# A change to a kernel

A Trainium2 kernel in Tile. Each change is traced through the code before it is run; then its result is given, and at the end why.

## The inputs

The reference program's inputs, by name, type and shape:

~~~text
L0_attn_hidden_states: float32 [8, 512, 256]
L0_attn_attention_mask: float32 [4, 256]
L0_attn_rel_embeddings: float32 [128, 256]
L0_attn_Wq: float32 [256, 256]
L0_attn_bq: float32 [256]
L0_attn_Wk: float32 [256, 256]
L0_attn_bk: float32 [256]
L0_attn_Wv: float32 [256, 256]
L0_attn_bv: float32 [256]
L0_attn_Wo: float32 [256, 256]
L0_attn_bo: float32 [256]
L0_attn_ln_scale: float32 [256]
L0_attn_ln_bias: float32 [256]
L0_ffn_W1: float32 [1024, 256]
L0_ffn_b1: float32 [1024]
L0_ffn_W2: float32 [256, 1024]
L0_ffn_b2: float32 [256]
L0_ffn_scale: float32 []
L1_attn_Wqkv: float32 [768, 256]
L1_attn_bqkv: float32 [768]
L1_attn_Wproj: float32 [256, 256]
L1_attn_bproj: float32 [256]
L1_ffn_router_weight: float32 [32, 256]
L1_ffn_router_bias: float32 [32]
L1_ffn_gate_w: float32 [32, 128, 256]
L1_ffn_up_w: float32 [32, 128, 256]
L1_ffn_down_w: float32 [32, 256, 128]
L1_ffn_shared_gate_w: float32 [256, 256]
L1_ffn_shared_up_w: float32 [256, 256]
L1_ffn_shared_down_w: float32 [256, 256]
~~~

## The kernel

This version passes the check below. Parts that the changes do not touch are left out, as marked.

~~~python
from collections import deque
from contextlib import ExitStack
from functools import partial
import numpy as np
import concourse.bass as bass
import concourse.tile as tile
from concourse import mybir
from concourse._compat import with_exitstack
from concourse.masks import make_identity
F32 = mybir.dt.float32
I32 = mybir.dt.int32
U32 = mybir.dt.uint32
AF = mybir.ActivationFunctionType
ALU = mybir.AluOpType
AX = mybir.AxisListType
PSUM = bass.MemoryType.PSUM
DRAM = bass.MemoryType.DRAM
P = 128
B, S, H = 8, 512, 256
NT = S // P
# ... lines 21 to 28 stand in the diff
NE = 32
TOPK = 4
ROUTE_SCALE = 2.5
LOW = -3.0e38
NTOK = B * S
NB = B * NT
NS = NTOK * TOPK // P + NE
ROW = 264
def _batch_norm_stats(nc, pool, tiles, eps, mhalf):
    n = len(tiles)
    mv = pool.tile([P, n, 2], F32, tag=f"mv{n}", name="mv")
    for i, t in enumerate(tiles):
        st = pool.tile([P, 6], F32, tag="bnst", name="st", bufs=4)
        nc.vector.bn_stats(st, t)
        nc.vector.bn_aggr(mv[:, i, :], st)
    var = pool.tile([P, n], F32, tag=f"var{n}", name="var")
    nc.vector.tensor_scalar(var, mv[:, :, 1], eps, None, ALU.add)
# ... lines 46 to 48 left out
def _normalize(nc, out, x, mv, rstd, i):
    nc.vector.tensor_scalar(out, x, mv[:, i, 0:1], rstd[:, i : i + 1], ALU.subtract, ALU.mult)
class _Evacuate:
    def __init__(self, nc, pattern="av"):
        self.nc, self.pattern, self.n = nc, pattern, 0
    def __call__(self, out, in_):
        on = self.pattern[self.n % len(self.pattern)]
        self.n += 1
        if on == "a":
            self.nc.scalar.copy(out, in_)
        else:
            self.nc.vector.tensor_copy(out, in_)
def _transpose_rows(nc, psum, evac, outT, tiles, ident):
    n = len(tiles)
    for k in range(NK):
        pt = psum.tile([P, S], F32, tag="misc", name="pt")
        for i, t in enumerate(tiles):
            nc.tensor.transpose(pt[:, i * P : (i + 1) * P], t[:, k * P : (k + 1) * P], ident)
        evac(outT[:, k, :], pt[:, : n * P])
def _l0_attention(nc, tc, a, x, ident, mhalf):
# ... lines 69 to 133 stand in the diff
                    _normalize(nc, xn[:, t, :], x[b][:, t, :], mv, rstd, t)
            def turn(k):
                pt = ps_m.tile([P, S], F32, tag="misc", name="pt")
# ... lines 137 to 155 stand in the diff
                    nc.tensor.matmul(
                        pv[:, :H], xnT[:, k, t * P : (t + 1) * P], wv[:, k, :], start=k == 0, stop=k == NK - 1
                    )
                nc.vector.tensor_tensor(
                    v[:, t, :, :HD],
                    pv[:, :H].rearrange("p (h d) -> p h d", d=HD),
# ... lines 162 to 277 stand in the diff
            def norm():
                mv, rstd = _batch_norm_stats(nc, sb, [xn[:, t, :] for t in range(NT)], 1e-7, mhalf)
                for t in range(NT):
                    _normalize(nc, xn[:, t, :], xn[:, t, :], mv, rstd, t)
                    nc.gpsimd.tensor_tensor(xn[:, t, :], xn[:, t, :], rows["ln_scale"], ALU.mult)
# ... lines 283 to 357 stand in the diff
        wp = pool("f_w", 1)
        sb = pool("f_sb", 2)
        ps_h = pool("f_psh", 3, space=PSUM)
        ps_o = pool("f_pso", 2, space=PSUM)
        ps_m = pool("f_psm", 3, space=PSUM)
        evac = _Evacuate(nc)
        w1 = wp.tile([P, NK, FF], F32, tag="w1", name="w1")
        w2 = wp.tile([P, NF, H], F32, tag="w2", name="w2")
        nc.sync.dma_start(w1, a["w1T"].rearrange("(k p) m -> p k m", p=P))
        nc.sync.dma_start(w2, a["w2T"].rearrange("(k p) m -> p k m", p=P))
        b1 = wp.tile([P, NF], F32, tag="b1", name="b1")
        nc.scalar.dma_start(b1, a["b1_col"])
        b2 = wp.tile([P, H], F32, tag="b2", name="b2")
        nc.scalar.dma_start(b2, a["b2"].partition_broadcast(P))
        scale = wp.tile([P, 1], F32, tag="scale", name="scale")
        nc.scalar.dma_start(scale, a["lora_scale"].partition_broadcast(P))
# ... lines 374 to 377 left out
        own = wp.tile([16, 4], F32, tag="own", name="own")
        nc.scalar.dma_start(own, a["own"])
        empty = wp.tile([P, ROW], F32, tag="empty", name="empty")
        nc.gpsimd.memset(empty, 0.0)
        fill = nc.sync.dma_start(
            rows.rearrange("(s p) c -> p s c", p=P), empty.unsqueeze(1).to_broadcast([P, NS, ROW])
# ... lines 384 to 386 left out
        with nc.allow_non_contiguous_dma(reason="a column of rows"):
            numbers = nc.sync.dma_start(
                rows.rearrange("(s p) c -> p s c", p=P)[:, :, H : H + 1].bitcast(I32), spare.unsqueeze(2)
            )
        few = []
        for n in range(2):
# ... lines 393 to 396 left out
            for t in tiles.values():
                nc.gpsimd.memset(t, 0.0)
            few.append(tiles)
        for b in range(B):
            ev1, ev2, gather1, gather2 = few[b % 2].values()
            mv, rstd = _batch_norm_stats(nc, sb, [x[b][:, t, :] for t in range(NT)], 1e-5, mhalf)
            xn = sb.tile([P, NT, H], F32, tag="xn", name="xn")
            for t in range(NT):
                _normalize(nc, xn[:, t, :], x[b][:, t, :], mv, rstd, t)
            xnT = sb.tile([P, NK, S], F32, tag="xnT", name="xnT")
            _transpose_rows(nc, ps_m, evac, xnT, [xn[:, t, :] for t in range(NT)], ident)
            pe1 = ps_m.tile([P, S], F32, tag="misc", name="pe1")
            nc.tensor.matmul(pe1[:4, :H], pick1, xn[:, 0, :], start=True, stop=True)
            nc.vector.scalar_tensor_tensor(
                ev1[:4],
                pe1[:4, :H].unsqueeze(1).to_broadcast([4, 4, H]),
                scale[:4],
                own[:4].unsqueeze(2).to_broadcast([4, 4, H]),
                ALU.mult,
                ALU.mult,
            )
            pe2 = ps_m.tile([P, S], F32, tag="misc", name="pe2")
            for r in range(4):
                nc.tensor.matmul(
                    pe2[:16, :64],
                    pick2[:, r, :],
                    xn[:, 0, :].rearrange("p (a r) -> p r a", r=4)[:, r, :],
# ... lines 424 to 426 left out
            nc.vector.scalar_tensor_tensor(
                ev2[:16],
                pe2[:16, :64].unsqueeze(1).to_broadcast([16, 4, 64]),
                scale[:16],
                own.unsqueeze(2).to_broadcast([16, 4, 64]),
                ALU.mult,
                ALU.mult,
# ... lines 434 to 436 left out
            nc.gpsimd.tensor_copy(odd2[:, :, 12:16], xnT[:, :, 10:17:2])
            pt = ps_m.tile([P, S], F32, tag="misc", name="ptl")
            for k in range(NK):
                nc.tensor.matmul(pt[:4, :], xnT[:, k, 2:9:2], xnT[:, k, :], start=k == 0, stop=k == NK - 1)
# ... lines 441 to 443 left out
            for f in range(NF):
                fs = slice(f * P, (f + 1) * P)
                ph = ps_h.tile([P, S], F32, tag="psh", name="ph")
                for k in range(NK):
                    nc.tensor.matmul(ph, w1[:, k, fs], xnT[:, k, :], start=k == 0, stop=False)
                nc.tensor.matmul(ph, ev1f[:, fs], gather1, start=False, stop=True)
                nc.scalar.activation(hT[:, f, :], ph, AF.Gelu, bias=b1[:, f : f + 1])
            pu = ps_m.tile([P, S], F32, tag="misc", name="pu")
# ... lines 452 to 461 left out
            for t in range(NT):
                ts = slice(t * P, (t + 1) * P)
                po = ps_o.tile([P, S], F32, tag="pso", name="po")
                for f in range(NF):
                    nc.tensor.matmul(po[:, :H], hT[:, f, ts], w2[:, f, :], start=f == 0, stop=False)
                nc.tensor.matmul(
                    po[:, :H], gather2[:, ts], ev2.rearrange("p i a -> p (i a)"), start=False, stop=True
                )
                nc.gpsimd.tensor_tensor(x[b][:, t, :], x[b][:, t, :], b2, ALU.add)
                nc.vector.tensor_tensor(x[b][:, t, :], x[b][:, t, :], po[:, :H], ALU.add)
        return fill, numbers
def _l1_attention(nc, tc, a, x, ident, mhalf):
    seen = [4] * 4 + [8] * 4
    with ExitStack() as ctx:
        pool = lambda name, bufs, **kw: ctx.enter_context(tc.tile_pool(name=name, bufs=bufs, **kw))
        wp = pool("b_w", 1)
        sb = pool("b_sb", 2)
        ps_q = pool("b_psq", 4, space=PSUM)
        ps_m = pool("b_psm", 3, space=PSUM)
        evac = _Evacuate(nc, "a")
# ... lines 482 to 487 left out
        nc.scalar.dma_start(bqkv, a["bqkv"].partition_broadcast(P))
        nc.scalar.dma_start(bproj, a["bproj"].partition_broadcast(P))
        def tokens(t):
            mv, rstd = _batch_norm_stats(nc, sb, [x[n][:, t, :] for n in range(B)], 1e-5, mhalf)
            qkv = sb.tile([P, B, 3 * H], F32, tag="qkv", name="qkv")
            for n in range(B):
                xl = sb.tile([P, H], F32, tag="xl", name="xl", bufs=3)
                _normalize(nc, xl, x[n][:, t, :], mv, rstd, n)
                xlT = sb.tile([P, NK, P], F32, tag="xlT", name="xlT", bufs=3)
                pt = ps_m.tile([P, S], F32, tag="misc", name="pt")
# ... lines 498 to 500 left out
                for c0, c1 in ((0, 2 * H), (2 * H, 3 * H)):
                    pq = ps_q.tile([P, S], F32, tag="psq", name="pq")
# ... lines 503 to 508 left out
        def mix(t, qkv):
            sc = sb.tile([P, B, 8, NH], F32, tag="sc", name="sc")
            for n in range(B):
                m = seen[n]
                prod = sb.tile([P, 8, H], F32, tag="prod", name="prod")
# ... lines 514 to 526 left out
            for n0, m in ((0, 4), (4, 8)):
# ... lines 528 to 534 left out
                total = sb.tile([P, 4, NH], F32, tag="total", name="total")
                nc.vector.tensor_reduce(total, s.rearrange("p n m h -> p n h m"), AX.X, ALU.add)
                rec = sb.tile([P, 4, NH], F32, tag="rec", name="rec")
# ... lines 538 to 540 left out
            for n in range(B):
                m = seen[n]
                prod = sb.tile([P, 8, H], F32, tag="prodv", name="prodv")
# ... lines 544 to 553 left out
                pt = ps_m.tile([P, S], F32, tag="misc", name="pt2")
# ... lines 555 to 557 left out
                pp = ps_m.tile([P, S], F32, tag="misc", name="pp")
# ... lines 559 to 568 left out
def _l1_ffn(nc, tc, a, x, out, ident, mhalf, rows, results, filled):
    with ExitStack() as ctx:
        pool = lambda name, bufs, **kw: ctx.enter_context(tc.tile_pool(name=name, bufs=bufs, **kw))
        wp = pool("m_w", 1)
        sb = pool("m_sb", 2)
        ps_g = pool("m_psg", 4, space=PSUM)
        ps_o = pool("m_pso", 2, space=PSUM)
        ps_m = pool("m_psm", 2, space=PSUM)
        evac = _Evacuate(nc)
# ... lines 578 to 583 left out
        rb, before = consts["router_bias"], consts["before"]
        dest = wp.tile([P, NB, TOPK], I32, tag="dest", name="dest")
        nc.sync.dma_start(dest, a["dest"])
        earlier = wp.tile([P, P], F32, tag="earlier", name="earlier")
        nc.sync.dma_start(earlier, a["earlier"])
        ones = wp.tile([P, P], F32, tag="ones", name="ones")
# ... lines 590 to 596 left out
        def route(b):
            mv, rstd = _batch_norm_stats(nc, sb, [x[b][:, t, :] for t in range(NT)], 1e-5, mhalf)
            xn = [payload[NT * b + t] for t in range(NT)]
# ... lines 600 to 604 left out
            pl = ps_m.tile([P, NT, NE], F32, tag="misc", name="pl")
# ... lines 606 to 610 left out
            scores = sb.tile([P, NT, NE], F32, tag="scores", name="scores")
# ... lines 612 to 623 left out
            same = sb.tile([P, NT, 4, 4], F32, tag="same", name="same")
# ... lines 625 to 657 left out
            total = sb.tile([P, NT], F32, tag="total", name="total")
# ... lines 659 to 664 left out
        for half in range(2):
# ... lines 666 to 673 left out
        def hidden(b, half):
            gate, up, _ = shared[half]
# ... lines 676 to 685 left out
        def add_shared(b, hids):
            for t in range(NT):
                po = ps_o.tile([P, S], F32, tag="pso", name="po")
# ... lines 689 to 701 left out
        def placed():
            n = wp.tile([P, NE], F32, tag="n", name="n")
            pn = ps_m.tile([P, S], F32, tag="misc", name="pn")
            nc.tensor.matmul(pn[:, :NE], ones, past[:, NB, :], start=True, stop=True)
            nc.vector.tensor_copy(n, pn[:, :NE])
            wide = wp.tile([P, NE, NE], F32, tag="wide", name="wide")
# ... lines 708 to 725 left out
            half = NB // 2
            for h in range(2):
                ts = slice(h * half, (h + 1) * half)
                pk = ps_m.tile([P, S], F32, tag="misc", name="pk")
# ... lines 730 to 741 left out
            slot = wp.tile([P, NB, TOPK], I32, tag="slot", name="slot")
            nc.vector.tensor_scalar(slot, top[:, :, :TOPK], 1.0, None, ALU.subtract)
            ws = wp.tile([P, TOPK, NB], F32, tag="ws", name="ws")
            for k in range(TOPK):
                eq = sb.tile([P, NB, NE], F32, tag="eq", name="eq")
                nc.vector.tensor_tensor(eq, key, top[:, :, k : k + 1].to_broadcast([P, NB, NE]), ALU.is_equal)
                nc.vector.tensor_tensor(eq, eq, wt, ALU.mult)
                nc.vector.tensor_reduce(ws[:, k, :], eq, AX.X, ALU.add)
            far = wp.tile([P, NS, NE], F32, tag="far", name="far")
            nc.vector.tensor_tensor(
                far,
                consts["tiles"].unsqueeze(2).to_broadcast([P, NS, NE]),
                behind.unsqueeze(1).to_broadcast([P, NS, NE]),
# ... lines 755 to 757 left out
            nc.vector.tensor_reduce(expert, far, AX.X, ALU.add)
# ... lines 759 to 761 left out
        slot, ws, expert = placed()
        scattered = {"rows": [], "results": []}
        def after(ins, others):
            info = mybir.DependencyInfo(mybir.DependencyClass.Sync, mybir.DependencyReason.DATA)
            for o in others:
                tc.add_manual_dep(ins.ins, o.ins.name, info, reason="rows of DRAM")
        def disjoint(ins, group):
# ... lines 769 to 772 left out
            scattered[group].append(ins)
        for k in range(TOPK):
            for t in range(NB):
# ... lines 776 to 778 left out
                disjoint(
                    nc.gpsimd.indirect_dma_start(
                        rows,
                        bass.IndirectOffsetOnAxis(ap=slot[:, t, k : k + 1].bitcast(U32), axis=0),
# ... lines 783 to 788 left out
        def fetch(s):
            w = sb.tile([P, 3 * H], F32, tag="w", name="w", bufs=6)
            e = nc.sync.value_load(expert[0:1, s : s + 1], min_val=0, max_val=NE - 1)
            nc.sync.dma_start(w, a["experts"][bass.ds(e, 1)].rearrange("e p c -> (e p) c"))
            r = sb.tile([P, ROW], F32, tag="r", name="r", bufs=8)
# ... lines 794 to 796 left out
        def spread(r):
            pt = ps_m.tile([P, S], F32, tag="misc", name="ptr")
            for k in range(NK):
                nc.tensor.transpose(pt[:, k * P : (k + 1) * P], r[:, k * P : (k + 1) * P], ident)
            rT = sb.tile([P, H], F32, tag="rT", name="rT", bufs=3)
            nc.vector.tensor_copy(rT, pt[:, :H])
            return rT
        def expert_hidden(w, rT):
# ... lines 805 to 814 left out
            act = sb.tile([P, P], F32, tag="acte", name="acte", bufs=3)
            nc.scalar.activation(act, pg[:, :P], AF.Silu)
            hid = sb.tile([P, P], F32, tag="hide", name="hide", bufs=3)
            nc.vector.tensor_tensor(hid, act, pg[:, P : 2 * P], ALU.mult)
            return hid
        def send(w, r, hid):
            po = ps_o.tile([P, S], F32, tag="pso", name="poe")
            nc.tensor.matmul(po[:, :H], hid, w[:, 2 * H :], start=True, stop=True)
            y = sb.tile([P, H], F32, tag="y", name="y", bufs=4)
            nc.scalar.activation(y, po[:, :H], AF.Copy, scale=r[:, H + 1 : H + 2])
            disjoint(
                nc.gpsimd.indirect_dma_start(
                    results,
                    bass.IndirectOffsetOnAxis(ap=r[:, H : H + 1].bitcast(U32), axis=0),
# ... lines 829 to 835 left out
        with tc.manual_schedule():
            tiles = {s: fetch(s) for s in range(AHEAD)}
            turned = {s: spread(tiles[s][1]) for s in range(2)}
            hid = expert_hidden(tiles[0][0], turned.pop(0))
            for s in range(NS):
                if s + AHEAD < NS:
                    tiles[s + AHEAD] = fetch(s + AHEAD)
                if s + 2 < NS:
                    turned[s + 2] = spread(tiles[s + 2][1])
                ahead = expert_hidden(tiles[s + 1][0], turned.pop(s + 1)) if s + 1 < NS else None
                send(*tiles.pop(s), hid)
                hid = ahead
        for b in range(B):
            for t in range(NT):
                i = NT * b + t
                z = sb.tile([P, TOPK, H], F32, tag="z", name="z", bufs=3)
# ... lines 852 to 856 left out
                nc.gpsimd.tensor_tensor(z[:, 3, :], z[:, 3, :], z[:, 2, :], ALU.add)
                for k in (0, 1, 3):
                    nc.vector.tensor_tensor(x[b][:, t, :], x[b][:, t, :], z[:, k, :], ALU.add)
            nc.sync.dma_start(out[b].rearrange("(t p) c -> p t c", p=P), x[b])
@with_exitstack
def decoder_kernel(ctx: ExitStack, tc: tile.TileContext, a: dict, out: bass.AP):
    nc = tc.nc
    keep = ctx.enter_context(tc.tile_pool(name="keep", bufs=1))
    x = []
    for b in range(B):
        t = keep.tile([P, NT, H], F32, tag=f"x{b}", name=f"x{b}")
        nc.sync.dma_start(t, a["x"][b].rearrange("(t p) c -> p t c", p=P))
        x.append(t)
    ident = keep.tile([P, P], F32, tag="ident", name="ident")
    make_identity(nc, ident)
    mhalf = keep.tile([P, 8], F32, tag="mhalf", name="mhalf")
    nc.gpsimd.memset(mhalf, -0.5)
    dram = ctx.enter_context(tc.tile_pool(name="sorted", bufs=1, space=DRAM))
    rows = dram.tile([NS * P, ROW], F32, tag="rows", name="rows")
    results = dram.tile([(NTOK * TOPK + NS * P), H], F32, tag="results", name="results")
    _l0_attention(nc, tc, a, x, ident, mhalf)
    filled = _l0_ffn(nc, tc, a, x, ident, mhalf, rows)
    _l1_attention(nc, tc, a, x, ident, mhalf)
    _l1_ffn(nc, tc, a, x, out, ident, mhalf, rows, results, filled)
def _buckets(r):
    d = np.abs(r)
    d = np.where(d < 32, 31, d)
# ... lines 884 to 900 stand in the diff
    pick2 = np.zeros((P, 4, 16), np.float32)
    for q in range(4):
        pick2[9 + 2 * i, q, 4 * q + i] = 1.0
    own = np.tile(np.eye(4, dtype=np.float32), (4, 1))
# ... lines 905 to 912 stand in the diff
        "before": before,
        "lower": np.tril(np.ones((NE, NE), np.float32), -1),
        "starts": (P * np.arange(NE)).astype(np.float32),
        "tiles": np.arange(NS).astype(np.float32),
        "earlier": np.triu(np.ones((P, P), np.float32), 1),
        "dest": (
            (P * np.arange(NB)[None, :, None] + m[:, None, None]) * TOPK + np.arange(TOPK)
        ).astype(np.int32),
        "spare": (NTOK * TOPK + P * np.arange(NS)[None, :] + m[:, None]).astype(np.int32),
    }
def _spread(w):
    out = np.zeros((*w.shape[:-1], NH, 32), w.dtype)
    out[..., :HD] = w.reshape(*w.shape[:-1], NH, HD)
    return out.reshape(*w.shape[:-1], NH * 32)
def _experts(gate, up, down):
    halves = lambda w: w.transpose(0, 2, 1).reshape(NE, NK, P, P).transpose(0, 2, 1, 3).reshape(NE, P, H)
    return np.concatenate([halves(gate), halves(up), down.transpose(0, 2, 1)], axis=2)
# ... lines 930 to 942 stand in the diff
        "ln_bias": v["L0_attn_ln_bias"],
        "relT": v["L0_attn_rel_embeddings"].T,
        "w1T": v["L0_ffn_W1"].T,
        "w2T": v["L0_ffn_W2"].T,
        "b1_col": v["L0_ffn_b1"].reshape(NF, P).T,
        "b2": v["L0_ffn_b2"],
        "lora_scale": v["L0_ffn_scale"].reshape(1),
        "wqkvT": v["L1_attn_Wqkv"].T,
        "wprojT": v["L1_attn_Wproj"].T,
        "bqkv": v["L1_attn_bqkv"],
        "bproj": v["L1_attn_bproj"],
        "routerT": v["L1_ffn_router_weight"].T,
        "router_bias": v["L1_ffn_router_bias"],
        "experts": _experts(v["L1_ffn_gate_w"], v["L1_ffn_up_w"], v["L1_ffn_down_w"]),
        "sgateT": v["L1_ffn_shared_gate_w"].T,
        "supT": v["L1_ffn_shared_up_w"].T,
        "sdownT": v["L1_ffn_shared_down_w"].T,
        **_constants(),
    }
def kernel(**inputs):
# ... lines 963 to 966 left out
    for name, v in _layout({k: np.asarray(v) for k, v in inputs.items()}).items():
        v = np.ascontiguousarray(v)
        arrays[f"in_{name}"] = v
        args[name] = nc.dram_tensor(f"in_{name}", v.shape, mybir.dt.from_np(v.dtype), kind="ExternalInput").ap()
    out = nc.dram_tensor("out", (B, S, H), F32, kind="ExternalOutput").ap()
# ... lines 972 to 975 left out
~~~

## The check

Each version is built for the chip and then run in the instruction-level simulator with its race detector on. The run must end, and the outputs must be finite and agree with the reference within bounds. A version can fail by a data race, a semaphore race, a deadlock, NaN or inf, wrong values, a read of memory that it has not written, or a refusal by the build. The simulator fills memory that was never written with NaN and refuses most reads of bytes that still belong to an earlier tile. Tile gives a tile its slot at its first write; tiles of one tag take their slots in the order in which the code first writes them, while other ready work may be reordered; a deadlock over slots is found when the kernel is built. The race detector takes semaphore waits and drains, with what follows from them, as order. Queue order serves between TensorE's matmuls and transposes, except in the row-tile case below; on another engine it does not order a compute instruction's write after an earlier compute instruction's read, whatever the distance. It also counts as data races, when nothing orders them, two engines on one PSUM bank and 32-partition quadrant, reads included; two matmuls from different row tiles of one tiling mode into one bank and quadrant; and two Pool instructions in which different Q7 cores both read or both write the same 16 partitions, the cores being counted from each operand's start partition. A wait on an engine's compute instruction covers its earlier compute instructions. Most reads of SBUF or PSUM bytes last written under another tensor's name are refused, padding included.

## Change 1, to the kernel above

~~~diff
--- before.py
+++ after.py
@@ -21,8 +21,9 @@
 NK = H // P
 NH, HD = 16, 16
 NG = 4
-W = 512
+W = 256
 WIN = 3 * P
+NSHIFT = 4
 SCALE = 1.0 / float(np.sqrt(np.float32(48.0)))
 FF = 1024
 NF = FF // P
@@ -69,65 +70,125 @@
     with ExitStack() as ctx:
         pool = lambda name, bufs, **kw: ctx.enter_context(tc.tile_pool(name=name, bufs=bufs, **kw))
         wp = pool("a_w", 1)
-        dram = pool("a_dram", 6, space=DRAM)
+        dram = pool("a_dram", 1, space=DRAM)
         ps_a = pool("a_psa", 2, space=PSUM)
         ps_s = pool("a_pss", 3, space=PSUM)
         ps_t = pool("a_pst", 1, space=PSUM)
-        ps_m = pool("a_psm", 2, space=PSUM)
+        ps_c = pool("a_psc", 1, space=PSUM)
+        ps_m = pool("a_psm", 1, space=PSUM)
         evac = _Evacuate(nc)
-        wq = wp.tile([P, NK, H], F32, tag="wq", name="wq")
-        wk = wp.tile([P, NK, H], F32, tag="wk", name="wk")
+        wq = wp.tile([P, NK, NH, 32], F32, tag="wq", name="wq")
+        wk = wp.tile([P, NK, NH, 32], F32, tag="wk", name="wk")
         wv = wp.tile([P, NK, H], F32, tag="wv", name="wv")
         wo = wp.tile([P, NG, H], F32, tag="wo", name="wo")
-        nc.sync.dma_start(wk, a["wk"].rearrange("(k p) m -> p k m", p=P))
-        nc.sync.dma_start(wq, a["wq"].rearrange("(k p) m -> p k m", p=P))
+        nc.sync.dma_start(wk.rearrange("p k h e -> p k (h e)"), a["wk_pad"].rearrange("(k p) m -> p k m", p=P))
+        nc.sync.dma_start(wq.rearrange("p k h e -> p k (h e)"), a["wq_pad"].rearrange("(k p) m -> p k m", p=P))
         nc.scalar.dma_start(wv, a["wv"].rearrange("(k p) m -> p k m", p=P))
         nc.scalar.dma_start(wo, a["wo_pad"].rearrange("(g p) m -> p g m", p=P))
-        bq = wp.tile([P, NK], F32, tag="bq", name="bq")
-        bk = wp.tile([P, NK], F32, tag="bk", name="bk")
-        nc.scalar.dma_start(bq, a["bq_col"])
-        nc.scalar.dma_start(bk, a["bk_col"])
         rows = {}
         for name in ("bv", "bo", "ln_scale", "ln_bias"):
             rows[name] = wp.tile([P, H], F32, tag=name, name=name)
             nc.scalar.dma_start(rows[name], a[name].partition_broadcast(P))
-        heads = wp.tile([P, P // HD], F32, tag="heads", name="heads")
-        nc.scalar.dma_start(heads, a["head_rows"])
-        sums = wp.tile([P, P], F32, tag="sums", name="sums")
-        nc.scalar.dma_start(sums, a["sum_rows"])
-        posc = wp.tile([P, NK, W], F32, tag="posc", name="posc")
-        posp = wp.tile([P, NK, W], F32, tag="posp", name="posp")
+        aside = wp.tile([P, 2, P], F32, tag="aside", name="aside")
+        nc.scalar.dma_start(aside[:, 0, :], a["later"])
+        nc.scalar.dma_start(aside[:, 1, :], a["earlier"])
+        posc = wp.tile([P, NG, W], F32, tag="posc", name="posc")
+        posp = wp.tile([P, NG, W], F32, tag="posp", name="posp")
+        bias = wp.tile([P, 4, NG], F32, tag="bias", name="bias")
+        shift = [dram.tile([4 * P, 2 * W], F32, tag=f"shift{n}", name=f"shift{n}") for n in range(NSHIFT)]
         with tc.tile_pool(name="a_pos", bufs=1) as pp:
+            zeros = pp.tile([P, 2 * W], F32, tag="zeros", name="zeros")
+            nc.gpsimd.memset(zeros, 0.0)
+            for d in shift:
+                nc.sync.dma_start(
+                    d.rearrange("(q p) w -> p q w", p=P), zeros.unsqueeze(1).to_broadcast([P, 4, 2 * W])
+                )
             relT = pp.tile([P, NK, P], F32, tag="relT", name="relT")
             nc.sync.dma_start(relT, a["relT"].rearrange("(k p) m -> p k m", p=P))
-            bk_row = pp.tile([P, H], F32, tag="bk_row", name="bk_row")
-            nc.sync.dma_start(bk_row, a["bk"].partition_broadcast(P))
             oh = pp.tile([P, 2, W], F32, tag="oh", name="oh")
             nc.sync.dma_start(oh, a["onehot"].rearrange("t p w -> p t w"))
-            pk_ps = ps_m.tile([P, W], F32, tag="misc", name="pk_ps")
-            for k in range(NK):
-                nc.tensor.matmul(pk_ps[:, :H], relT[:, k, :], wk[:, k, :], start=k == 0, stop=k == NK - 1)
-            pk = pp.tile([P, H], F32, tag="pk", name="pk")
-            nc.vector.tensor_tensor(pk, pk_ps[:, :H], bk_row, ALU.add)
-            for g in range(NK):
+            tail = pp.tile([P, 2], F32, tag="tail", name="tail")
+            nc.sync.dma_start(tail, a["tail"])
+            b_rows = {}
+            for name in ("bq", "bk"):
+                b_rows[name] = pp.tile([P, NH, 32], F32, tag=name, name=name)
+                nc.sync.dma_start(b_rows[name].rearrange("p h e -> p (h e)"), a[name + "_pad"].partition_broadcast(P))
+            def position_keys(lhsT, out):
+                ps = ps_m.tile([P, S], F32, tag="misc", name="pk_ps")
+                keys = ps[:, :H].rearrange("p (h d) -> p h d", d=HD)
+                for k in range(NK):
+                    nc.tensor.matmul(keys, lhsT(k), wk[:, k, :, :HD], start=k == 0, stop=k == NK - 1)
+                nc.vector.tensor_tensor(
+                    out, keys, b_rows["bk"][:, :, :HD], ALU.add
+                )
+            pk = pp.tile([P, NH, 32], F32, tag="pk", name="pk")
+            nc.vector.memset(pk, 0.0)
+            position_keys(lambda k: relT[:, k, :], pk[:, :, :HD])
+            ends = []
+            for n, c in enumerate((P - 1, 0)):
+                f = pp.tile([P, NH, HD], F32, tag=f"end{n}", name=f"end{n}")
+                position_keys(lambda k: relT[:, k, c : c + 1].to_broadcast([P, P]), f)
+                ends.append(f)
+            for g in range(NG):
                 for t, dst in ((0, posc), (1, posp)):
-                    pe = ps_a.tile([P, W], F32, tag="psa", name="pe")
-                    nc.tensor.matmul(pe, pk[:, g * P : (g + 1) * P], oh[:, t, :], start=True, stop=True)
+                    pe = ps_a.tile([P, S], F32, tag="psa", name="pe")
+                    nc.tensor.matmul(
+                        pe[:, :W], pk[:, 4 * g : 4 * g + 4, :].rearrange("p h e -> p (h e)"), oh[:, t, :], start=True, stop=True
+                    )
                     if t == 0:
-                        nc.vector.tensor_copy(dst[:, g, :], pe)
+                        nc.vector.tensor_copy(dst[:, g, :], pe[:, :W])
                     else:
-                        nc.scalar.mul(dst[:, g, :], pe, SCALE)
+                        nc.scalar.mul(dst[:, g, :], pe[:, :W], -SCALE)
+                    nc.vector.tensor_copy(dst[:, g, W - 1 : W], tail[:, t : t + 1])
+            for (w, name), e0 in (((wq, "bq"), HD), ((wk, "bk"), HD + 2)):
+                for n, f in enumerate(ends):
+                    e = e0 + n
+                    for k in range(NK):
+                        prod = pp.tile([P, NH, HD], F32, tag="prod", name="prod")
+                        nc.vector.tensor_tensor(prod, w[:, k, :, :HD], f, ALU.mult)
+                        nc.vector.tensor_reduce(w[:, k, :, e : e + 1].rearrange("p h e -> p (h e)"), prod, AX.X, ALU.add)
+                    prod = pp.tile([P, NH, HD], F32, tag="prod", name="prod")
+                    nc.vector.tensor_tensor(prod, b_rows[name][:, :, :HD], f, ALU.mult)
+                    nc.vector.tensor_reduce(b_rows[name][:, :, e : e + 1].rearrange("p h e -> p (h e)"), prod, AX.X, ALU.add)
+            pb = ps_m.tile([P, S], F32, tag="misc", name="pb")
+            for n, (name, e) in enumerate((("bq", HD + 2), ("bq", HD + 3), ("bk", HD), ("bk", HD + 1))):
+                row = pp.tile([P, NH, 32], F32, tag=f"row{n}", name=f"row{n}")
+                nc.vector.tensor_copy(row, b_rows[name])
+                nc.vector.memset(row[:, :, e : e + 1], 1.0)
+                for g in range(NG):
+                    c = NG * n + g
+                    nc.tensor.matmul(
+                        pb[:, c : c + 1],
+                        row[:, 4 * g : 4 * g + 4, :].rearrange("p h e -> p (h e)"),
+                        ident[:, 0:1],
+                        start=True,
+                        stop=True,
+                    )
+            flat = bias.rearrange("p n g -> p (n g)")
+            nc.vector.tensor_scalar(flat[:, : 2 * NG], pb[:, : 2 * NG], -SCALE, None, ALU.mult)
+            nc.vector.tensor_copy(flat[:, 2 * NG :], pb[:, 2 * NG : 4 * NG])
         sb = pool("a_sb", 2)
         vpads = []
         for n in range(2):
             v = wp.tile([P, NT, NH, 32], F32, tag=f"v{n}", name=f"v{n}")
             nc.gpsimd.memset(v, 0.0)
-            nc.gpsimd.memset(v[:, :, :, HD : HD + 1], 1.0)
             vpads.append(v)
-        def project(b):
+        winc = []
+        for n in range(2):
+            for i in range(NT):
+                w = wp.tile([P, 2, S], F32, tag=f"winc{n}{i}", name=f"winc{n}{i}")
+                nc.gpsimd.memset(w, 0.0)
+                winc.append(w)
+        ctx_ps = ps_c.tile([P, S], F32, tag="ctx", name="ctx_ps")
+        def near(i):
+            lo, hi = max(0, i - 1), min(NT, i + 2)
+            return lo, hi, (lo - i + 1) * P, (hi - i + 1) * P
+        states, sm = {}, {}
+        def begin(b):
             xn = sb.tile([P, NT, H], F32, tag="xn", name="xn")
             xnT = sb.tile([P, NK, S], F32, tag="xnT", name="xnT", bufs=1)
-            qT, kT, v = [], [], vpads[b % 2]
+            v = vpads[b % 2]
+            states[b] = xn, xnT, v
             def norm():
                 mv, rstd = _batch_norm_stats(nc, sb, [x[b][:, t, :] for t in range(NT)], 1e-5, mhalf)
                 for t in range(NT):
@@ -137,19 +198,6 @@
                 for t in range(NT):
                     nc.tensor.transpose(pt[:, t * P : (t + 1) * P], xn[:, t, k * P : (k + 1) * P], ident)
                 evac(xnT[:, k, :], pt)
-            def half(g, w, out):
-                pq = ps_m.tile([P, S], F32, tag="misc", name="pq")
-                for k in range(NK):
-                    nc.tensor.matmul(
-                        pq, w[:, k, g * P : (g + 1) * P], xnT[:, k, :], start=k == 0, stop=k == NK - 1
-                    )
-                if w is wq:
-                    t = sb.tile([P, S], F32, tag="qT", name="qT", bufs=4)
-                    nc.vector.tensor_scalar(t, pq, bq[:, g : g + 1], SCALE, ALU.add, ALU.mult)
-                else:
-                    t = sb.tile([P, S], F32, tag="kT", name="kT", bufs=4)
-                    nc.scalar.activation(t, pq, AF.Identity, bias=bk[:, g : g + 1])
-                out.append(t)
             def values(t):
                 pv = ps_m.tile([P, S], F32, tag="misc", name="pv")
                 for k in range(NK):
@@ -162,116 +210,157 @@
                     rows["bv"].rearrange("p (h d) -> p h d", d=HD),
                     ALU.add,
                 )
-            steps = [norm] + [partial(turn, k) for k in range(NK)]
-            for g in range(NK):
-                steps += [partial(half, g, wq, qT), partial(half, g, wk, kT)]
-            steps += [partial(values, t) for t in range(NT)]
-            return steps, (xn, qT, kT, v)
-        def near(i):
-            lo, hi = max(0, i - 1), min(NT, i + 2)
-            return lo, hi, (lo - i + 1) * P, (hi - i + 1) * P
-        def positions(state, hp):
-            _, qT, kT, _ = state
-            g = 2 * hp // 8
-            shifted = ([], [])
-            own = ([], [])
+            return [norm] + [partial(turn, k) for k in range(NK)], [partial(values, t) for t in range(NT)]
+        def project(b, g):
+            xnT = states[b][1]
+            sm[b, g] = out = [sb.tile([P, S], F32, tag=f"sm{n}", name=f"sm{n}") for n in range(4)]
+            def half(w, n, scale):
+                pq = ps_m.tile([P, S], F32, tag="misc", name="pq")
+                for k in range(NK):
+                    nc.tensor.matmul(
+                        pq,
+                        w[:, k, 4 * g : 4 * g + 4, :].rearrange("p h e -> p (h e)"),
+                        xnT[:, k, :],
+                        start=k == 0,
+                        stop=k == NK - 1,
+                    )
+                nc.scalar.activation(out[n], pq, AF.Identity, bias=bias[:, n, g : g + 1], scale=scale)
+                nc.vector.tensor_scalar(out[n + 1], pq, scale, bias[:, n + 1, g : g + 1], ALU.mult, ALU.add)
+            return [partial(half, wq, 0, -SCALE), partial(half, wk, 2, 1.0)]
+        def heads(hp):
+            r = 2 * (hp % 2)
+            return [slice(32 * (r + j), 32 * (r + j) + 32) for j in range(2)]
+        def strips(n, i, pas):
+            b, hp = units[n]
+            st = sb.tile([P, 4, W], F32, tag="strip", name="strip", bufs=3)
             for j in range(2):
-                row = heads[:, (2 * hp + j) % 8 : (2 * hp + j) % 8 + 1]
-                for t, src in enumerate((qT[g], kT[g])):
-                    m = sb.tile([P, S], F32, tag=f"own{t}", name="own", bufs=5)
-                    nc.vector.tensor_scalar(m, src, row, None, ALU.mult)
-                    own[t].append(m)
-            def strip(i, t, pos):
+                nc.scalar.copy(st[:, 2 * j : 2 * j + 2, :].rearrange("p t w -> p (t w)"), pas[j])
+            own = sb.tile([P, 2, 2, P], F32, tag="own", name="own", bufs=2)
+            nc.gpsimd.tensor_tensor(
+                own,
+                aside.unsqueeze(2).to_broadcast([P, 2, 2, P]),
+                st[:, :, W - 1 : W].rearrange("p (j t) o -> p t j o", t=2).to_broadcast([P, 2, 2, P]),
+                ALU.mult,
+            )
+            d = shift[(NT * n + i) % NSHIFT]
+            nc.sync.dma_start(
+                bass.AP(d.tensor, d.offset + P + 1, [[2 * W, P], [2 * W * P, 4], [1, W - 1]]), st[:, :, : W - 1]
+            )
+            wc = winc[NT * (n % 2) + i]
+            wk_ = sb.tile([P, 2, WIN], F32, tag="winp", name="winp", bufs=7)
+            def read():
                 lo, hi, c0, c1 = near(i)
-                st = sb.tile([P, 2, W], F32, tag="strip", name="strip", bufs=3)
-                for j in range(2):
-                    pa = ps_a.tile([P, W], F32, tag="psa", name="pa")
-                    nc.tensor.matmul(
-                        pa, own[t][j][:, i * P : (i + 1) * P], pos[:, g, :], start=True, stop=True
-                    )
-                    evac(st[:, j, :], pa)
-                d = dram.tile([2, P, W], F32, tag="shift", name="shift")
-                nc.sync.dma_start(d.rearrange("j p w -> p j w"), st)
-                win = sb.tile([P, 2, WIN], F32, tag=f"win{t}", name="win", bufs=8)
-                shifted[t].append(win)
-                reads.append(
-                    lambda: nc.sync.dma_start(
-                        win[:, :, c0:c1],
+                for t, dst in ((0, wc[:, :, lo * P : hi * P]), (1, wk_[:, :, c0:c1])):
+                    nc.sync.dma_start(
+                        dst,
                         bass.AP(
                             d.tensor,
-                            d.offset + P - 1 + c0,
-                            [[W - 1, P], [P * W, 2], [1, c1 - c0]],
+                            d.offset + t * 2 * W * P + P + c0,
+                            [[2 * W - 1, P], [4 * W * P, 2], [1, c1 - c0]],
                         ),
                     )
-                )
-                if len(reads) > 1:
-                    reads.pop(0)()
-            steps = [
-                partial(strip, i, t, pos) for i in range(NT) for t, pos in enumerate((posc, posp))
-            ]
-            return steps, (shifted, own)
-        def scores(hp, placed, i, j):
-            shifted, own = placed
-            g = 2 * hp // 8
-            q, k = own[0][j], own[1][j]
+                for t, dst in ((0, wc[:, :, i * P : (i + 1) * P]), (1, wk_[:, :, P : 2 * P])):
+                    nc.gpsimd.tensor_tensor(dst, dst, own[:, t], ALU.add)
+            reads.append(read)
+            wins[n, i] = wc, wk_
+        def products(n, i):
+            b, hp = units[n]
+            s = sm[b, hp // 2]
+            scs = [ps_s.tile([P, S], F32, tag="pss", name="sc") for j in range(2)]
+            cut = i * P
+            for n0, c0, c1 in ((0, 0, cut), (1, cut, S)):
+                if c0 == c1:
+                    continue
+                for sc, rs in zip(scs, heads(hp)):
+                    nc.tensor.matmul(
+                        sc[:, c0:c1], s[n0][rs, cut : cut + P], s[2 + n0][rs, c0:c1], start=c0 == 0, stop=False,
+                        skip_group_check=True,
+                    )
+            if n + 1 < len(units):
+                first_strips(n + 1, i)
+            return scs
+        def first_strips(n, i):
+            b, hp = units[n]
+            s = sm[b, hp // 2]
+            pas = [ps_a.tile([P, S], F32, tag="psa", name="pa") for j in range(2)]
+            for t, (src, pos) in enumerate(((s[0], posc), (s[2], posp))):
+                for pa, rs in zip(pas, heads(hp)):
+                    nc.tensor.matmul(
+                        pa[:, t * W : (t + 1) * W], src[rs, i * P : (i + 1) * P], pos[rs, hp // 2, :], start=True, stop=True,
+                    )
+            strips(n, i, pas)
+        def near_keys(n, i, j, sc):
             lo, hi, c0, c1 = near(i)
-            qs = slice(i * P, (i + 1) * P)
-            sc = ps_s.tile([P, S], F32, tag="pss", name="sc")
-            nc.tensor.matmul(sc, q[:, qs], k, start=True, stop=False)
-            for cols, jc, jp in (
-                (slice(0, lo * P), 0, slice(W - P, W)),
-                (slice(hi * P, S), W - 1, slice(0, P)),
-            ):
-                n = cols.stop - cols.start
-                if n:
-                    nc.tensor.matmul(
-                        sc[:, cols],
-                        q[:, qs],
-                        posc[:, g, jc : jc + 1].to_broadcast([P, n]),
-                        start=False,
-                        stop=False,
-                    )
-                    nc.tensor.matmul(sc[:, cols], posp[:, g, jp], k[:, cols], start=False, stop=False)
             for m in range(lo, hi):
                 nc.tensor.matmul(
                     sc[:, m * P : (m + 1) * P],
-                    shifted[1][m][:, j, (i - m + 1) * P : (i - m + 2) * P],
+                    wins[n, m][1][:, j, (i - m + 1) * P : (i - m + 2) * P],
                     ident,
                     start=False,
                     stop=m == hi - 1,
-                )
-            nc.vector.tensor_tensor(
-                sc[:, lo * P : hi * P], sc[:, lo * P : hi * P], shifted[0][i][:, j, c0:c1], ALU.add
-            )
-            nmax = sb.tile([P, 1], F32, tag="nmax", name="nmax", bufs=4)
-            nc.vector.tensor_reduce(nmax, sc, AX.X, ALU.max, negate=True)
-            e = sb.tile([P, S], F32, tag="e", name="e", bufs=3)
-            nc.scalar.activation(e, sc, AF.Exp, bias=nmax)
+                    is_transpose=True,
+                    skip_group_check=True,
+                )
+        def weights(n, i, j, sc):
+            b, hp = units[n]
+            e = sb.tile([P, S], F32, tag="e", name="e", bufs=4)
+            low = sb.tile([P, 1], F32, tag="low", name="low", bufs=6)
+            nc.vector.tensor_tensor_reduce(e, sc, wins[n, i][0][:, j, :], 1.0, -LOW, ALU.add, ALU.min, low)
+            r = 2 * (hp % 2) + j
+            nc.scalar.activation(e, e, AF.Exp, bias=low, scale=-1.0, accum_out=totals[b, hp // 2][:, i, r : r + 1])
             return e
-        def transposed(e):
+        def turned(e):
             et_ps = ps_t.tile([P, S], F32, tag="pst", name="et_ps")
             for m in range(NT):
                 ms = slice(m * P, (m + 1) * P)
                 nc.tensor.transpose(et_ps[:, ms], e[:, ms], ident)
-            et = sb.tile([P, S], F32, tag="et", name="et")
-            evac(et, et_ps)
+            et = sb.tile([P, S], F32, tag="et", name="et", bufs=4)
+            nc.vector.tensor_copy(et, et_ps)
             return et
-        def weigh(v, h, i, et, ctx_ps):
-            rs = slice(32 * (h % 4), 32 * (h % 4) + 32)
+        def weigh(n, i, ets):
+            b, hp = units[n]
+            v = states[b][2]
             for m in range(NT):
-                nc.tensor.matmul(
-                    ctx_ps[rs, i * P : (i + 1) * P],
-                    v[:, m, h, :],
-                    et[:, m * P : (m + 1) * P],
-                    start=m == 0,
-                    stop=m == NT - 1,
-                )
-        def finish(b, xn, cns):
+                for j, rs in enumerate(heads(hp)):
+                    nc.tensor.matmul(
+                        ctx_ps[rs, i * P : (i + 1) * P],
+                        v[:, m, 2 * hp + j, :],
+                        ets[j][:, m * P : (m + 1) * P],
+                        start=m == 0,
+                        stop=m == NT - 1,
+                        skip_group_check=True,
+                    )
+            if i < NT - 1:
+                return
+            g = hp // 2
+            if hp % 2 == 0:
+                contexts[b, g] = sb.tile([P, S], F32, tag="c", name="c", bufs=2)
+            half = slice(64 * (hp % 2), 64 * (hp % 2) + 64)
+            nc.scalar.copy(contexts[b, g][half], ctx_ps[half])
+            if hp % 2:
+                side.append(partial(divide, b, g))
+                if g == NG - 1:
+                    side.extend(finish(b))
+        def divide(b, g):
+            rec = sb.tile([P, NT, 4], F32, tag="rec", name="rec")
+            nc.vector.reciprocal(rec, totals.pop((b, g)))
+            wide = sb.tile([P, NT, P], F32, tag="wide", name="wide", bufs=1)
+            nc.gpsimd.tensor_copy(
+                wide.rearrange("p i (r e) -> p i r e", e=32), rec.unsqueeze(3).to_broadcast([P, NT, 4, 32])
+            )
+            spread = ps_m.tile([P, S], F32, tag="misc", name="spread")
+            for i in range(NT):
+                nc.tensor.transpose(spread[:, i * P : (i + 1) * P], wide[:, i, :], ident)
+            cn = sb.tile([P, S], F32, tag="cn", name="cn", bufs=5)
+            nc.vector.tensor_tensor(cn, contexts.pop((b, g)), spread, ALU.mult)
+            cns[b].append(cn)
+        def finish(b):
+            xn = states[b][0]
             def out(t):
                 po = ps_m.tile([P, S], F32, tag="misc", name="po")
                 for g in range(NG):
                     nc.tensor.matmul(
-                        po[:, :H], cns[g][:, t * P : (t + 1) * P], wo[:, g, :], start=g == 0, stop=g == NG - 1
+                        po[:, :H], cns[b][g][:, t * P : (t + 1) * P], wo[:, g, :], start=g == 0, stop=g == NG - 1
                     )
                 nc.vector.tensor_tensor(xn[:, t, :], xn[:, t, :], po[:, :H], ALU.add)
                 nc.gpsimd.tensor_tensor(xn[:, t, :], xn[:, t, :], rows["bo"], ALU.add)
@@ -283,75 +372,66 @@
                     nc.gpsimd.tensor_tensor(xn[:, t, :], xn[:, t, :], rows["ln_bias"], ALU.add)
                     nc.gpsimd.tensor_tensor(x[b][:, t, :], x[b][:, t, :], xn[:, t, :], ALU.add)
             return [partial(out, t) for t in range(NT)] + [norm]
-        def context(ctx_ps):
-            c = sb.tile([P, S], F32, tag="c", name="c", bufs=1)
-            nc.scalar.copy(c, ctx_ps)
-            def divide(done):
-                total = ps_m.tile([P, S], F32, tag="misc", name="total")
-                nc.tensor.matmul(total, sums, c, start=True, stop=True)
-                rec = sb.tile([P, S], F32, tag="rec", name="rec", bufs=1)
-                nc.vector.reciprocal(rec, total)
-                cn = sb.tile([P, S], F32, tag="cn", name="cn", bufs=5)
-                nc.vector.tensor_tensor(cn, c, rec, ALU.mult)
-                done.append(cn)
-            return divide
-        reads = []
-        side = deque()
         units = [(b, hp) for b in range(B) for hp in range(NH // 2)]
-        blocks = [(i, j) for i in range(NT) for j in range(2)]
-        states = {}
-        todo, states[0] = project(0)
-        for step in todo:
-            step()
-        strips, placed = positions(states[0], 0)
-        for step in strips:
-            step()
+        reads, urgent, side, wins, totals, contexts = [], deque(), deque(), {}, {}, {}
         cns = {b: [] for b in range(B)}
-        waiting = deque()
-        def weigh_next():
-            n, i, j, et = waiting.popleft()
-            b, hp = units[n]
-            if (hp % 2, i, j) == (0, 0, 0):
-                open_ctx.append(ps_m.tile([P, S], F32, tag="misc", name="ctx_ps"))
-            weigh(states[b][3], 2 * hp + j, i, et, open_ctx[-1])
-            if (hp % 2, i, j) == (1, NT - 1, 1):
-                side.append(partial(context(open_ctx.pop()), cns[b]))
-                if hp == NH // 2 - 1:
-                    side.extend(finish(b, states[b][0], cns[b]))
-        open_ctx, es = [], deque()
-        for n, (b, hp) in enumerate(units):
-            if hp == NH // 2 - 4 and b + 1 < B:
-                todo, states[b + 1] = project(b + 1)
-                side.extend(todo)
-            strips, upcoming = [], None
-            if n + 1 < len(units):
-                nb, nhp = units[n + 1]
-                if nb != b:
-                    while side:
-                        side.popleft()()
-                strips, upcoming = positions(states[nb], nhp)
-            for m, (i, j) in enumerate(blocks):
-                es.append((n, i, j, scores(hp, placed, i, j)))
-                if m < len(strips):
-                    strips[m]()
-                elif reads:
+        with tc.manual_schedule():
+            turns, vals = begin(0)
+            for f in turns + project(0, 0) + vals:
+                f()
+            for i in range(NT):
+                first_strips(0, i)
+                if i:
                     reads.pop(0)()
-                if side:
-                    side.popleft()()
-                if len(es) > 2:
-                    un, ui, uj, e = es.popleft()
-                    waiting.append((un, ui, uj, transposed(e)))
-                if len(waiting) > 1:
-                    weigh_next()
-            placed = upcoming
-        while es:
-            un, ui, uj, e = es.popleft()
-            waiting.append((un, ui, uj, transposed(e)))
-            weigh_next()
-        while waiting:
-            weigh_next()
-        while side:
-            side.popleft()()
+            reads.pop(0)()
+            es, ets = None, deque()
+            def drain(now):
+                nonlocal es
+                done = es and [turned(es[1][0])]
+                new = None
+                if now:
+                    n, i, scs = now
+                    new = []
+                    for j in range(2):
+                        near_keys(n, i, j, scs[j])
+                        new.append(weights(n, i, j, scs[j]))
+                    new = (n, i), new
+                if done:
+                    ets.append((es[0], done + [turned(es[1][1])]))
+                es = new
+            for n, (b, hp) in enumerate(units):
+                if hp % 2 == 0:
+                    totals[b, hp // 2] = sb.tile([P, NT, 4], F32, tag="totals", name="totals", bufs=3)
+                    if hp in (0, NH // 2 - 2):
+                        while side:
+                            side.popleft()()
+                    if hp // 2 + 1 < NG:
+                        urgent.extend(project(b, hp // 2 + 1))
+                    elif b + 1 < B:
+                        urgent.extend(project(b + 1, 0))
+                        side.extend(vals)
+                    if hp // 2 == NG - 2 and b + 1 < B:
+                        turns, vals = begin(b + 1)
+                        side.extend(turns)
+                else:
+                    while urgent:
+                        urgent.popleft()()
+                for i in range(NT):
+                    scs = products(n, i)
+                    if len(reads) > 1 or n + 1 == len(units) and reads:
+                        reads.pop(0)()
+                    drain((n, i, scs))
+                    if len(ets) > 1:
+                        weigh(*ets[0][0], ets[0][1])
+                        ets.popleft()
+                    if urgent or side:
+                        (urgent or side).popleft()()
+            drain(None)
+            while ets:
+                weigh(*ets[0][0], ets[0][1])
+                ets.popleft()
+            while side:
+                side.popleft()()
 def _l0_ffn(nc, tc, a, x, ident, mhalf, rows):
     with ExitStack() as ctx:
         pool = lambda name, bufs, **kw: ctx.enter_context(tc.tile_pool(name=name, bufs=bufs, **kw))
@@ -884,17 +964,16 @@
     far = np.ceil(np.log(d / 32) / np.log(127 / 32) * 31 - 1e-6) + 32
     return np.where(d <= 32, d, far * np.sign(r)).astype(np.int64)
 def _constants():
-    j = np.arange(W)
-    r = 255 - j
     onehot = np.zeros((2, P, W), np.float32)
-    onehot[0, np.clip(_buckets(r) + 64, 0, 127), j] = 1.0
-    r = j - 255
-    onehot[1, np.clip(64 - _buckets(-r), 0, 127), j] = 1.0
-    head_rows = np.zeros((P, P // HD), np.float32)
-    head_rows[np.arange(P), np.arange(P) // HD] = 1.0
-    sum_rows = np.zeros((P, P), np.float32)
+    j = np.arange(W - 1)
+    for t, r in enumerate((127 - j, j - 127)):
+        place = 64 - _buckets(-r) if t else 64 + _buckets(r)
+        onehot[t, np.clip(place, 0, 127), j] += 1.0
+        onehot[t, np.where(r > 0, 127, 0), j] -= 1.0
     m = np.arange(P)
-    sum_rows[m // 32 * 32 + HD, m] = 1.0
+    tail = np.zeros((P, 2), np.float32)
+    for e, t, value in ((HD, 0, 1.0), (HD + 1, 0, -1.0), (HD + 2, 1, -SCALE), (HD + 3, 1, SCALE)):
+        tail[m % 32 == e, t] = value
     i = np.arange(4)
     pick1 = np.zeros((P, 4), np.float32)
     pick1[1 + 2 * i, i] = 1.0
@@ -905,8 +984,8 @@
     before = (i[None, :] < i[:, None]).astype(np.float32).reshape(16)
     return {
         "onehot": onehot,
-        "head_rows": head_rows,
-        "sum_rows": sum_rows,
+        "tail": tail,
+        "later": np.tril(np.ones((P, P), np.float32), -1),
         "pick1": pick1,
         "pick2": pick2,
         "own": own,
@@ -930,13 +1009,12 @@
 def _layout(v):
     return {
         "x": v["L0_attn_hidden_states"],
-        "wq": v["L0_attn_Wq"],
-        "wk": v["L0_attn_Wk"],
+        "wq_pad": _spread(v["L0_attn_Wq"]),
+        "wk_pad": _spread(v["L0_attn_Wk"]),
         "wv": v["L0_attn_Wv"],
         "wo_pad": _spread(v["L0_attn_Wo"].T).T,
-        "bq_col": v["L0_attn_bq"].reshape(NK, P).T,
-        "bk_col": v["L0_attn_bk"].reshape(NK, P).T,
-        "bk": v["L0_attn_bk"],
+        "bq_pad": _spread(v["L0_attn_bq"]),
+        "bk_pad": _spread(v["L0_attn_bk"]),
         "bv": v["L0_attn_bv"],
         "bo": v["L0_attn_bo"],
         "ln_scale": v["L0_attn_ln_scale"],
~~~

### Trace

1. The hunks, in order.
 - Constants: W goes from 512 to 256 and NSHIFT=4 is new.
 - Pools: DRAM gets four fixed `shift` tiles; PSUM becomes a_psa 2, a_pss 3, a_pst 1, a_psc 1, a_psm 1.
 - Weights: `wq`/`wk` padded to 32 per head; `aside`, `bias`, `posc`/`posp` [P,4,256].
 - Setup in `a_pos`: zero fill of `shift`, position keys, `ends`, extra weight columns 16..19, `pb`.
 - New `winc` (8 tiles) and one `ctx_ps`.
 - `begin`, `project`, `strips`, `products`, `near_keys`, `weights`, `turned`, `weigh` and `divide` replace the old steps, under `manual_schedule`.
 - Host side: `onehot`, `tail`, `later` and the padded layouts.

2. PSUM space: 2+3+1+1+1 = 8 banks, each tile [P,512] F32 = 2 KiB. That is exactly the eight banks the Trainium skill's PSUM page gives. It fits.

3. SBUF in bytes per partition.
 - keep: 8×4096 + 512 + 32 = 33312.
 - a_w: wq, wk, wo 12288; wv 2048; rows 4096; aside 1024; posc and posp 8192; bias 64; v 16384; winc 8×4096 = 32768. Sum 76864.
 - a_sb: xn 8192, xnT 4096, sm 4×2×2048 = 16384, strip 12288, own 4096, winp 7×3072 = 21504, e 8192, et 8192, c 4096, cn 10240, wide 2048. Sum 99328, plus about 1000 for small tiles.
 - Total about 210500, against about 208 KiB. About 2.5 KB remain. The `a_pos` tiles are released before `sb` opens.

4. Is the window arithmetic right? The write starts at `P + 1`, row pitch 512, 255 columns: strip column x lies at 129+x. The read is at 128+c0+c−p. For window column w, x = w−p−1. For t=0, r = 127−x = 128+p−w, and query minus key is 128+p−w. For t=1, r = x−127 = w−128−p, which also matches. Extremes: p=127,w=0 gives column 1; p=0,w=383 gives 511. Both lie inside the row, and columns outside 129..383 hold the zero fill. The head stride 4·W·P is two q-rows, matching q=2j+t. Closed.

5. Do deviations plus ends give the old score? `onehot` adds the bucket and subtracts 127 for r>0, else 0. Bucket 127 is reached at r=127 and 0 at r=−128, so deviations vanish beyond 127. Weight columns 16,17 of q hold q·f127 and q·f0; columns 18,19 of k hold k·f127 and k·f0. Bias puts a 1 at 18 (sm0), 19 (sm1), 16 (sm2), 17 (sm3). sm0·sm2 is −SCALE(q·k + q·f127 + k·f127); sm1·sm3 uses f0. `products` takes the first for columns below `cut`, the second from `cut` on. The diagonal block then needs f127−f0 where query>key: `own` uses `later` (column<row) for t=0 and `earlier` (column>row) for t=1, times the strip's last column, formed from `tail`. Signs: q already carries −SCALE, and tail for t=1 carries ∓SCALE. Consistent.

6. Softmax: scores are negated, `low` is the minimum starting from 3e38, and `exp(-e + low)` equals exp(score−max). Totals columns: i in 0..3, r = 2(hp%2)+j, so all 16 are written before `divide`. `wide` repeats each reciprocal over 32, and its transpose lands on row 32r+e, as in `ctx_ps`. Padding rows of c come from the zeros of v, so they are finite.

7. has_written. For i=0 the first pair is skipped and the second starts with c0=0, start=True. For i=2, columns 0..255 start and columns 256..511 do not: their bits were cleared with the bank, so they overwrite. `near_keys` then adds by `is_transpose=True, start=False` in fp32. Does an fp32 transpose add? The skill's PSUM page says only 1- and 2-byte transposes never accumulate, and that an fp32 one set its bits. It does not directly measure an fp32 add on trn2, so some doubt stays here.

8. Row tiles. Heads j=0,1 use rows 32r and 32(r+1), but write `scs[0]`/`scs[1]` and `pas[0]`/`pas[1]`, different banks. A bank goes to another row tile only after VectorE or ScalarE has read it, which PE waits for. The following transposes use all 128 rows, another tiling mode. `weigh` has K=128 and separate output quadrants, with start per quadrant. No conflicting pair is found.

9. Cross-engine PSUM: `pq` is read by ScalarE and VectorE, and Tile serializes two engines on one bank within a tensor. The `ctx_ps` half copy is tracked too. `tensor_tensor_reduce` has one PSUM input; GpSimd touches only SBUF.

10. Slots, in written order.
 - a_pss: products takes two, and both are consumed in the same trip's `drain`; three slots suffice.
 - e: two old plus two new = 4; the first old is turned before the new ones.
 - et: before `drain` one pair waits, afterwards two pairs = 4, then `weigh` frees one.
 - own: at most the pending strip plus the new one = 2.
 - winp: at unit n, i=3, blocks 2,3 of n plus 0..2 of n+1 are live, with 7 slots.
 - sm: the next group is written in the even unit, after the group before the current one was last read.
 - xnT (1 slot): `project(b,3)` is urgent at hp=4, i=0,1; the turns of b+1 follow from i=3.
 - cn: four per b in 5 slots, the outs ending in the next b's hp=1.
 No later release blocks an earlier write.

11. Reads before use. Read (n+1,3) is popped at unit n+1, i=0, before near_keys at i=2 needs m=3. Preamble: four strips, four reads. Last unit: `n + 1 == len(units) and reads` pops the remainder, of which there is one left from unit 62. `winp` for m=0 is written in 128..384 and read at blocks 1,2 only. `winc` is zeroed whole, and its window columns are the same for each i.

12. DRAM reuse: index (4n+i)%4 = i, so write (n+1,i) follows read (n,i) on the same tile, and Tile tracks accesses through `d.tensor`. The zero fill precedes and covers the whole tile.

13. Build rules. `w[:, k, :, e : e + 1].rearrange("p h e -> p (h e)")` merges a size-1 dimension, which leaves one step of 32. Row start 96 is among the legal tile positions. `bn` and evacuation paths keep their shapes. `es` is bound before `drain` declares it nonlocal; `vals` is set at hp=4 and used at hp=6. `a["later"]`, `a["tail"]`, `a["earlier"]` and the padded names all exist in the layout.

14. No fault follows from the printed lines. The riskiest new access is the accumulating fp32 transpose into `sc`: the columns' bits are set by the products before it, which makes it add. Thin SBUF room and the accumulate mode keep some risk. The forecast is a pass, with wrong values as the next likeliest end.

Verdict before the run: it passes the check (chance of passing: 72 in 100).

### Result

The version passed the check. It also gave the right result on a Trainium2 chip.

## Why change 1 passed

A near version deadlocked:

~~~text
DeadlockException: Deadlock detected!
Tile own_392 (needed by I-393, InstTensorTensor from kernel.py::239) is waiting for a slot of tag 'own' (without tag= or offset=, a tile's tag is its name) of pool 'a_sb' (bufs=2); all of that tag's slots are held by own_366, own_379.
If the tiles on a line above must be live at the same time, raise bufs= for their tag or give some of them another tag.
  line 1048, in kernel: with tile.TileContext(nc) as tc:
~~~

From that version to this one:

~~~diff
--- before.py
+++ after.py
@@ -382,6 +382,7 @@
             for i in range(NT):
                 first_strips(0, i)
-            while reads:
-                reads.pop(0)()
+                if i:
+                    reads.pop(0)()
+            reads.pop(0)()
             es, ets = None, deque()
             def drain(now):
@@ -967,5 +968,6 @@
     j = np.arange(W - 1)
     for t, r in enumerate((127 - j, j - 127)):
-        onehot[t, np.clip(_buckets(r) + 64, 0, 127), j] += 1.0
+        place = 64 - _buckets(-r) if t else 64 + _buckets(r)
+        onehot[t, np.clip(place, 0, 127), j] += 1.0
         onehot[t, np.where(r > 0, 127, 0), j] -= 1.0
     m = np.arange(P)
~~~

The place at which the near version failed is tag `own`, `bufs=2`. Each `strips` call first-writes one `own` tile, and its last readers are the Pool adds inside the deferred `read()`. With `manual_schedule` the code's order stands, so at most one earlier block may have its read outstanding when a new `own` is written.

In the preamble, `if i: reads.pop(0)()` keeps to that: strips 0, strips 1, read 0, strips 2 (which takes the slot of 0), read 1, strips 3, read 2, then the closing `reads.pop(0)()` issues read 3. In the main loop, `if len(reads) > 1` pops after each `products` call, so two are pending at most.

The near version ran all four `first_strips` before `while reads:`. Its third `own` (own_392) needed a slot while own_366 and own_379 were held by reads placed later in the code; the message names exactly these. That a tile takes its slot at its first write is the stated Tile behaviour; that each `own` keeps its slot until its last access, here the Pool adds in its `read()`, agrees with the message. That build gave no program.

The other differing lines, the `place` choice in `_constants`, change host table values and cannot affect slots; their effect alone is not run.

The trace in hindsight. Step 10 decided it: "at most the pending strip plus the new one = 2" is the true count, though it did not walk the preamble's pops; step 11 only totalled them as four strips, four reads. Step 11's "one left from unit 62" holds: after unit 62's last trip the pending read is that of unit 63, block 3, queued by `first_strips(n + 1, i)` and popped in unit 63's first trip. Step 7's doubt, whether an fp32 transpose with `start=False` adds, is settled by the right result on the chip for this use; so is step 3's thin SBUF room, since the build succeeded. Step 12 rested on a guess that accesses through `d.tensor` are tracked; the race-free run agrees.

To carry over. When reads of a pooled tile are deferred under a fixed schedule, count in the preamble as well as the loop how many tiles of the tag are written before the oldest one's last reader is issued, and compare with `bufs`.
